# A change to a kernel

A Trainium2 kernel in raw Bass. Each change is traced through the code before it is run; then its result is given, and at the end why.

## The inputs

From the reference program:

~~~python
kernel_name = 'mk_gnn_resnorm_d2_gnn_r16_7d6266'
~~~

The reference program's inputs, by name, type and shape:

~~~text
x: float32 [6250, 128]
src: int32 [200000]
dst: int32 [200000]
edge_attr_64: float32 [200000, 64]
L0_gnn_W1: float32 [128, 128]
L0_gnn_b1: float32 [128]
L0_gnn_bn1_g: float32 [128]
L0_gnn_bn1_b: float32 [128]
L0_gnn_W: float32 [128, 128]
L0_gnn_bias: float32 [128]
L0_gnn_bn2_g: float32 [128]
L0_gnn_bn2_b: float32 [128]
L1_gnn_wq: float32 [128, 128]
L1_gnn_bq: float32 [128]
L1_gnn_wk: float32 [128, 128]
L1_gnn_bk: float32 [128]
L1_gnn_wv: float32 [128, 128]
L1_gnn_bv: float32 [128]
L1_gnn_we: float32 [64, 128]
L1_gnn_be: float32 [128]
L1_gnn_wo: float32 [128, 128]
L1_gnn_bo: float32 [128]
~~~

## The kernel

This version passes the check below. Parts that the changes do not touch are left out, as marked.

~~~python
from contextlib import ExitStack
import concourse.bass as bass
from concourse import mybir
FP32 = mybir.dt.float32
FP16 = mybir.dt.float16
BF16 = mybir.dt.bfloat16
I32 = mybir.dt.int32
I16 = mybir.dt.int16
ALU = mybir.AluOpType
ACT = mybir.ActivationFunctionType
AX = mybir.AxisListType
P = 128
N = 6250
E = 200000
D = 128
F = 64
HEADS = 8
DK = D // HEADS
# ... lines 19 to 21 left out
NB = -(-N // P)
NP = NB * P
NL = N - (NB - 1) * P
T = -(-E // P)
TF = E // P
# ... lines 27 to 30 left out
NW = N // WD
# ... lines 32 to 38 left out
WPP = 5
WT = 3
WE = WT * P
NWT = NW * WT
COVER = ((0, 7), (1, 10), (5, 10))
AT_LO, AT_CODE = 4384, 0
TW = 15
WP = NW // WPP
GT = 4
GE = GT * P
GP = 2 * P
NG = -(-(E // GP + 1 + NB) // 8) * 4
# ... lines 51 to 57 stand in the diff
OWN = 10
KT = TF // P
STEPS = [(KT * P, TF - KT * P)] + [(g * P + a, n) for g in range(KT) for a, n in ((0, 43), (43, 43), (86, 42))]
CH = 391
NCH = 4
TC = CH * NCH
BK = 50
WORDS = 8
GRAPH = sum(-(-n // WORDS) * WORDS for n in (TC, 2 * TC, RR * SG * REC))
LATE = 11 * D
CONV = (3 * NALL + 1, 6, 16, 4, 6 * NALL, 512, 3 * NB, REC) + 8 * (P,) + (P // 2, P // 2)
SMALL = sum(-(-n // WORDS) * WORDS for n in CONV)
# ... lines 70 to 76 left out
class Chain:
    def __init__(self, engine, sem, base=0):
        self.engine, self.sem, self.n, self.base = engine, sem, 0, base
    def link(self, ins):
        ins.then_inc(self.sem, 1)
        self.n += 1
        self.engine.wait_ge(self.sem, self.base + self.n)
        return ins
def column(of):
    return of.rearrange("(p c) -> p c", c=1)
class Kernel:
# ... lines 88 to 91 left out
    def sem(self, name):
        if name not in self.sems:
            self.sems[name] = self.stack.enter_context(self.nc.semaphore(name))
        return self.sems[name]
    def sb(self, name, shape, dt, stack=None):
        return (stack or self.stack).enter_context(self.nc.sbuf_tensor(name, shape, dt))
def build(nc, io, out, upto=9):
# ... lines 99 to 113 stand in the diff
        k.vecs = k.sb("vecs", [P, 4], FP32)
        k.thr = k.sb("thr", [P, WPP], FP32)
        k.wlo, k.wcode = (of[:, at:at + NWT].bitcast(FP16).rearrange("p (g j c o) -> p g j c o", j=WPP, c=WT, o=2)
                          for of, at in ((k.deg, AT_LO), (k.h, AT_CODE)))
        k.iota, k.identb = k.sb("iota_b", [P, P], BF16), k.sb("identb", [P, P], BF16)
        with ExitStack() as graph:
            k.pos = k.sb("pos", [P, TC], I32, graph)
            k.dl = k.sb("dl", [P, TC, 2], I32, graph)
            k.recs = k.sb("recs", [P, RR, SG, REC], FP32, graph)
            k.wqkv, k.bqkv = k.sb("wqkv", [P, 3, D], FP32, graph), k.sb("bqkv", [P, 4, D], FP32, graph)
            k.we = k.sb("we", [P, 2, D], FP32, graph)
            k.wo, k.bo = k.sb("wo", [P, D], FP32, graph), k.sb("bo", [P, D], FP32, graph)
            k.ticks, k.par = k.sb("ticks", [P, 3 * NALL + 1], FP32, graph), k.sb("par", [P, 6], FP32, graph)
            k.sc, k.isc = k.sb("sc", [P, 16], FP32, graph), k.sb("isc", [P, 4], I32, graph)
# ... lines 128 to 134 left out
            pool_prep, dve_prep, pe_prep, act_prep, sp_prep = prepare(k)
            pool_adj, dve_adj, pe_adj, act_adj, sp_adj = adjacency(k)
            dve_conv, pe_conv, act_conv, sp_conv = convolve(k)
        with ExitStack() as late:
# ... lines 139 to 145 stand in the diff
                dve_proj, pe_proj, act_proj, sp_proj = project(k, attention)
                pool_att, dve_att, pe_att, act_att, sp_att = attend(k)
        with ExitStack() as last:
            k.sb("attention_rest", [P, GRAPH + LATE + SMALL], FP32, last)
            dve_fin, pe_fin, act_fin, sp_fin = finish(k, out)
        with nc.Block() as block:
            @block.gpsimd
            def _(g):
# ... lines 154 to 157 left out
            def _(sp):
# ... lines 159 to 165 left out
            def _(pe):
# ... lines 167 to 173 left out
            def _(act):
# ... lines 175 to 181 left out
            def _(v):
# ... lines 183 to 189 left out
def prepare(k):
    nc = k.nc
    with ExitStack() as s:
        sb = lambda name, shape, dt: k.sb(name, shape, dt, s)
        src_n, dst_n = (sb(n, [P, TC], I32) for n in ("src_n", "dst_n"))
        i1 = sb("i1", [P, TC], I32)
        heads = k.h[:, NWT:NWT + TF].bitcast(I32)
# ... lines 197 to 204 left out
        at = sb("begins", [P, 4, WPP], FP32)
        ati = sb("ati", [P, 2, WPP], I32)
        below = sb("below", [P, WPP], FP32)
        found = sb("found", [P, 12], FP32)
# ... lines 209 to 222 left out
        zero = sb("zero", [P, TC], FP32)
# ... lines 224 to 227 left out
        gf = zero[0:1, 0:NPR + 1]
        tpl = k.deg[:, 0:TPL * REC].rearrange("p (k c) -> p k c", c=REC)
        io = k.io
        sem = k.sem
        got_s = sem("edges_s_loaded")
        got_n, consts = sem("edges_n_loaded"), sem("a_consts")
        TEMPLATE, COUNTING, ALL = 1, 2, 3
# ... lines 235 to 240 left out
        sums = sem("prep_sums")
# ... lines 242 to 246 left out
        PS = k.ps
# ... lines 248 to 250 left out
        def sp_prep(sp):
            sp.wait_ge(made, TAILS)
            sp.dma_start(src_n[:, 0:TF], io["src_cols"]).then_inc(got_s, 16)
            sp.dma_start(src_n[0:TE, TF:TF + 1], io["src"][full:E].rearrange("(p c) -> p c", c=1)).then_inc(got_s, 16)
            sp.dma_start(heads[0:WP, :], io["dst_cols"][0:1, :].broadcast_to([WP, TF])).then_inc(heads_loaded, 16)
            runs = lambda of: of[0:KT * P * P].rearrange("(g q p) -> q g p", q=P, p=P)
            into = lambda t: t[:, 0:KT * P].rearrange("q (g p) -> q g p", p=P)
# ... lines 258 to 269 stand in the diff
            nc.gpsimd.memset(zc[:, 49:50], 1.0)
            nc.gpsimd.iota(k.thr[:, :], [[WD, WPP]], base=0, channel_multiplier=WD * WPP, allow_small_or_imprecise_dtypes=True)
            nc.gpsimd.memset(zc[:, 113:114], 1.0).then_inc(consts, 1)
# ... lines 273 to 299 left out
            for j in range(WPP):
                nc.gpsimd.indirect_dma_start(out=rows[0:WP, j, :], out_offset=None, in_=io["dst"][0:full].rearrange("(t p) -> t p", p=P),
                                             in_offset=bass.IndirectOffsetOnAxis(ap=ati[0:WP, 0, j:j + 1], axis=0)).then_inc(rows_loaded, 16)
            g.wait_ge(index_known, 2)
            for of, to in (("src", wsrc), ("dst", wdst)):
                for j in range(WPP):
                    nc.gpsimd.indirect_dma_start(out=to[0:WP, j, :], out_offset=None, in_=io[of].rearrange("(e o) -> e o", o=1),
                                                 in_offset=bass.IndirectOffsetOnAxis(ap=ati[0:WP, 1, j:j + 1], axis=0)).then_inc(rows_loaded, 16)
        def dve_prep(v):
            ch = Chain(v, sem("a_dve_chain"))
# ... lines 310 to 335 left out
            R = 113
# ... lines 337 to 358 left out
            V.tensor_copy(ati[0:WP, 0, :], at[0:WP, 0, :]).then_inc(index_known, 1)
# ... lines 360 to 375 left out
            for j in range(WPP):
                L(V.tensor_scalar(junk[j % 2][0:WP, 0:P], rowf[0:WP, j, :], k.thr[0:WP, j:j + 1], None, ALU.is_lt, ALU.add,
                                  accum_out=at[0:WP, 1, j:j + 1]))
            L(V.scalar_tensor_tensor(at[0:WP, 2, :], at[0:WP, 0, :], float(P), at[0:WP, 1, :], ALU.mult, ALU.add))
            L(V.tensor_scalar(at[0:WP, 2, :], at[0:WP, 2, :], float(E - WE), None, ALU.min))
            V.tensor_copy(ati[0:WP, 1, :], at[0:WP, 2, :]).then_inc(index_known, 1)
# ... lines 382 to 388 stand in the diff
            v.wait_ge(placed, BK + 1)
            V.tensor_copy(k.pos[:, KT * P:TC], posf[:, KT * P:TC]).then_inc(sem("positions_ready"), 1)
            for x in range(KT // 4):
# ... lines 392 to 402 stand in the diff
            L(V.tensor_single_scalar(flat(codef).bitcast(I32), flat(wsrc), P - 1, ALU.bitwise_and))
            V.tensor_copy(flat(lof), flat(codef).bitcast(I32)).then_inc(halves_made, 1)
            L(V.tensor_single_scalar(flat(wsrc), flat(wsrc), 7, ALU.arith_shift_right))
# ... lines 406 to 418 left out
            V.tensor_reduce(found[0:WP, 9:10], found[0:WP, 6:6 + WT], AX.X, ALU.add).then_inc(made, 1)
            V.tensor_tensor(flat(codef), flat(codef), flat(wdst).bitcast(FP32), ALU.add).then_inc(halves_made, 1)
            for j in range(WPP):
                v.wait_ge(turned, WPP + j + 1)
# ... lines 423 to 433 stand in the diff
            nc.scalar.activation(sel[:, :, :], selc[:, :].rearrange("p (b o) -> p b o", o=1).broadcast_to([P, BK, P]), ACT.Copy).then_inc(sel_ready, 1)
            act.wait_ge(made, HEADS_F)
            for j in range(WPP):
                if j >= 2:
                    act.wait_ge(heads_counted, j - 1)
                nc.scalar.activation(junk[j % 2][0:WP, :], headf[0:WP, :], ACT.Sign, bias=below[0:WP, j:j + 1],
                                     accum_out=at[0:WP, 0, j:j + 1]).then_inc(heads_counted, 1)
            act.wait_ge(sums, GE_SUMMED)
            for j in range(WPP):
                act.wait_ge(turned, j + 1)
                nc.scalar.activation(k.wlo[:, :, j, :, :].rearrange("p g c o -> p c g o"), twice(PS, j), ACT.Copy).then_inc(taken, 1)
        def pe_prep(pe):
            pe.wait_ge(consts, COUNTING)
            pe.sem_inc(eqf_a, MS)
            pe.sem_inc(placed, 1)
            pe.sem_inc(ranked, 2)
            def count(b, slot, first=False):
# ... lines 451 to 484 left out
            for x in range(KT // 4):
                for y in range(4):
                    last = nc.tensor.transpose(PS[:, 4 + x, y * P:(y + 1) * P], posf[:, (4 * x + y) * P:(4 * x + y + 1) * P], k.ident[:, :])
                last.then_inc(sums, 1)
# ... lines 489 to 491 left out
            last.then_inc(sums, 1)
            def turn(of, n, j):
                for c in range(WT):
                    last = nc.tensor.transpose(PS[:, 4 + j % 4, c * WP:(c + 1) * WP], of[0:WP, j, c * P:(c + 1) * P], k.ident[0:WP, 0:WP])
                last.then_inc(turned, 1)
# ... lines 497 to 503 left out
            nc.tensor.matmul(PS[0:32, 3, 0:1], allones[0:WP, :], found[0:WP, 9:10], start=True, stop=True).then_inc(sums, 1)
        return pool_prep, dve_prep, pe_prep, act_prep, sp_prep
def adjacency(k):
    nc, sem, PS, io = k.nc, k.sem, k.ps, k.io
    DVE, PE, ACTE, SPE = mybir.EngineType.DVE, mybir.EngineType.PE, mybir.EngineType.Activation, mybir.EngineType.SP
    SL = 4
    PUT = 4
    STEP, TAKEN = 4, 6
# ... lines 512 to 518 stand in the diff
        onesq = k.onesq
        def block(q):
            return blk[:, 1 - q, :].rearrange("p (h d) -> p h d", h=NB)
        tail = blk[:, 1, 0:NB * BT]
        used = {"deg": 0, "h": AT_CODE + NWT}
        ends = {"deg": AT_LO, "h": NB * MW}
        def of(name, n):
            at, all_ = used[name], {"deg": k.deg, "h": k.h}[name]
# ... lines 527 to 543 left out
        consts = sem("b_consts")
        ready, done = sem("window_onehots"), sem("window_products")
# ... lines 546 to 555 left out
        src_c, dst_c, i1 = (tmp(TC).bitcast(I32) for _ in range(3))
        tmn, tmx, most, least, hf, df, wf = (tmp(TC) for _ in range(7))
        nat = tmp(22 * P).bitcast(I32)[0:71, :]
        nat_t = tmp(TE).bitcast(I32)[0:1, :]
        mm = tmp(2 * 22)[0:71, :].rearrange("p (r c) -> p r c", r=2)
# ... lines 561 to 575 left out
        def pool_adj(g):
# ... lines 577 to 581 left out
            nc.gpsimd.iota(wbase[:, :], [[1, NW]], base=0, channel_multiplier=0,
                           allow_small_or_imprecise_dtypes=True).then_inc(consts, 1)
# ... lines 584 to 589 left out
        def dve_adj(v):
# ... lines 591 to 594 left out
            v.wait_ge(sem("form_known"), 1)
# ... lines 596 to 601 left out
            def five(f, q):
# ... lines 603 to 608 left out
                for c, (least, end) in enumerate(COVER):
                    wide = (end - least) * HC
                    to = ohc[q][:, begin[c]:begin[c] + WPP * wide].rearrange("p (t x) -> p t x", t=WPP)
# ... lines 612 to 701 left out
            pe.wait_ge(sem("form_known"), 1)
# ... lines 703 to 771 left out
            act.wait_ge(sem("form_known"), 1)
# ... lines 773 to 825 left out
            sp.wait_ge(sem("form_known"), 1)
# ... lines 827 to 880 left out
    of = k.io["edge_attr_64"]
# ... lines 882 to 889 left out
    nc, sem = k.nc, k.sem
    G = nc.gpsimd
    loaded = [sem(f"rec_loaded{q}") for q in range(RR)]
    sent = [sem(f"rec_sent{q}") for q in range(RR)]
    copied = sem("rec_copied")
    total = [sum(n for s, (_, n) in enumerate(STEPS) if s % RR == q) for q in range(RR)]
# ... lines 896 to 928 left out
    G.indirect_dma_start(out=k.rec_d, out_offset=bass.IndirectOffsetOnAxis(ap=k.pos[0:TE, TF:TF + 1], axis=0),
                         in_=k.rec_tail[0:TE, :], in_offset=None).then_inc(sent[0], 16)
# ... lines 931 to 933 left out
    g.sem_inc(sem("records_placed"), 1)
def convolve(k):
    nc, sem, PS, io = k.nc, k.sem, k.ps, k.io
    with ExitStack() as s:
        sb = lambda name, shape, dt: k.sb(name, shape, dt, s)
# ... lines 939 to 942 left out
        ticks, par, sc, isc, stats, scr, dcol = k.ticks, k.par, k.sc, k.isc, k.stats, k.scr, k.dcol
# ... lines 944 to 953 left out
        loaded_w, loaded_x, consts = sem("c_weights_loaded"), [sem(f"x_t_loaded{c}") for c in range(4)], sem("c_consts")
# ... lines 955 to 960 left out
        u_ready, m_ready, hi_done, split = sem("u_ready"), sem("m_ready"), sem("m_hi"), sem("m_split")
# ... lines 962 to 970 left out
            def load(g, b, width, tail):
                for c in range(UN):
                    sp.wait_ge(a_free, g * UN + c + 1)
                    if tail:
                        src = k.a_d[1][0, :, c * UH * width:(c + 1) * UH * width]
                    else:
                        src = k.a_d[0][bass.ds(b, 1), :, c * UH * width:(c + 1) * UH * width].rearrange("b p c -> (b p) c")
                    sp.dma_start(adj[:, c, 0:UH * width], src).then_inc(a_loaded[c], 16)
# ... lines 979 to 1238 left out
BATCHES = [(t, min(4, NB - t)) for t in range(0, NB, 4)]
def normalise(k, v, ch, V, mv, rooted_sem, root_sem, x1):
    L = ch.link
# ... lines 1242 to 1245 left out
def project(k, stack):
    nc, sem, PS, io = k.nc, k.sem, k.ps, k.io
    if True:
        sb = lambda name, shape, dt: k.sb(name, shape, dt, stack)
        xin, wqkv, bqkv = k.xin, k.wqkv, k.bqkv
# ... lines 1251 to 1254 left out
        loaded, late, convolved = sem("x_loaded"), sem("late_weights"), sem("convolved")
# ... lines 1256 to 1301 left out
        def act_proj(act):
            A = nc.scalar
# ... lines 1304 to 1312 left out
            def evacuate(n):
                t, m = BATCHES[n]
                act.wait_ge(x1_turned, n + 1)
                A.activation(x1t[:, t * P:(t + m) * P], PS[:, 2 + n % 2, 0:m * P], ACT.Copy).then_inc(x1t_ready, 1)
# ... lines 1317 to 1323 left out
        def dve_proj(v):
            V = nc.vector
            ch = Chain(v, sem("d_dve_chain"))
# ... lines 1327 to 1347 left out
            def scales(g):
# ... lines 1349 to 1351 left out
                V.scalar_tensor_tensor(mv[:, a:e, 3], mv[:, a:e, 0], -1.0, mv[:, a:e, 2], ALU.mult, ALU.mult).then_inc(scaled, 1)
            v.wait_ge(late, LATE_ALL)
# ... lines 1354 to 1356 left out
            def bias(x):
# ... lines 1358 to 1363 left out
                V.tensor_tensor(kvs[:, n % 2, t % 4:t % 4 + m, :], PS[:, 4 + t % 4:4 + t % 4 + m, D:3 * D], spread(bkv, m), ALU.add).then_inc(biased, 1)
# ... lines 1365 to 1376 left out
            to_root(2, last)
            bias(2 * len(GROUPS[2]))
            scales(2)
# ... lines 1380 to 1505 stand in the diff
            whole = NB * MW // P * P
            A.activation(k.h[:, 0:whole].rearrange("p (a c) -> p a c", c=P),
                         k.ident[:, :].rearrange("p (a c) -> p a c", a=1).broadcast_to([P, whole // P, P]), ACT.Copy, scale=0.0)
# ... lines 1509 to 1572 stand in the diff
    with ExitStack() as s:
        sb = lambda name, shape, dt: k.sb(name, shape, dt, s)
        wo, bo = k.wo, k.bo
# ... lines 1576 to 1583 left out
        def sp_fin(sp):
            full = len(BATCHES) - 1
            for n, (t, m) in enumerate(BATCHES):
# ... lines 1587 to 1589 left out
                else:
                    sp.dma_start(out[t * P:N, :], x1[0:NL, t, :]).then_inc(stored, 16)
            sp.wait_ge(stored, 16 * len(BATCHES))
# ... lines 1593 to 1618 left out
        def dve_fin(v):
            V = nc.vector
            ch = k.links
# ... lines 1622 to 1624 left out
            def weigh(n):
                t, m = BATCHES[n]
                if n >= 2:
                    v.wait_ge(turned, n - 1)
                for x in range(m):
                    last = V.tensor_tensor(o[:, n % 2, x, :].rearrange("p (h d) -> p h d", d=DK), acc[:, t + x, 0:D].rearrange("p (h d) -> p h d", d=DK),
                                           inv[:, t + x, :].rearrange("p (h o) -> p h o", o=1).broadcast_to([P, HEADS, DK]), ALU.mult)
                last.then_inc(ready, 1)
# ... lines 1633 to 1659 left out
def kernel(**inputs):
# ... lines 1661 to 1670 left out
    for n, a in given.items():
        arrays[f"in_{n}"] = a
        io[n] = nc.dram_tensor(f"in_{n}", a.shape, _mybir.dt.from_np(a.dtype), kind="ExternalInput").ap()
# ... lines 1674 to 1677 left out
~~~

## The check

Each version is built for the chip and then run in the instruction-level simulator with its race detector on. The run must end, and the outputs must be finite and agree with the reference within bounds. A version can fail by a data race, a semaphore race, a deadlock, NaN or inf, wrong values, a read of memory that it has not written, or a refusal by the build. The simulator fills memory that was never written with NaN and refuses most reads of bytes that still belong to an earlier tile.

## Change 1, to the kernel above

~~~diff
--- before.py
+++ after.py
@@ -51,7 +51,16 @@
 NPR = 2 * NG
 REC = 68
 RD, RL = F, F + 1
-TPL = 13
+TPL = 16
+SPARE = 2
+QR = 4
+LOOPS = NG // QR + SPARE
+LEAD = 8
+PAIRS = 2 * QR * LOOPS
+Q_AT = LEAD + PAIRS + 8
+LONG_AT, GATHER_AT, WINDOW_AT, SHIFT_AT, ENDS_AT = Q_AT + 1, Q_AT + 2, Q_AT + 3, Q_AT + 4, Q_AT + 8
+WC3 = 3
+REACH = WC3 * P
 MW = D + HEADS
 RR = 2
 SG = 44
@@ -99,15 +108,15 @@
     k = Kernel(nc, io)
     with k.stack:
         dram = lambda name, shape, dt: nc.dram_tensor(name, shape, dt).ap()
-        k.rec_d = dram("records", (NG * GE, REC), FP32)
+        k.rec_d = dram("records", (QR * LOOPS * GE, REC), FP32)
         k.a_d = [dram("adj_full", (NBLK, P, NB * BD), FP16), dram("adj_tail", (1, P, NB * BT), FP16)]
         k.deg_d = dram("degrees", (NP,), FP32)
         k.root_d = dram("inverse_roots", (NP,), FP32)
         k.tmm_d = dram("tile_range", (2, TC), FP32)
         k.wtab_d = dram("window_table", (WP * TW,), I32)
-        k.kv_d = dram("kv_table", (NP, 2 * D), FP32)
+        k.kv_d = dram("kv_table", (NP + REACH, 2 * D), FP32)
         k.ps = k.stack.enter_context(nc.psum_tensor("ps", [P, 8, 512], FP32))
-        k.gb = k.sb("gb", [1, LEAD + NPR + 12], I32)
+        k.gb = k.sb("gb", [1, ENDS_AT], I32)
         k.ident = k.sb("ident", [P, P], FP32)
         k.deg = k.sb("deg", [P, NP], FP32)
         k.h = k.sb("h", [P, NB * MW], FP32)
@@ -139,7 +148,13 @@
             k.rec = k.sb("rec", [P, 4, GT, REC], FP32, late)
             k.kv = k.sb("kv", [P, 4, GT, 2 * D], FP32, late)
             k.ohf, k.msg = k.sb("ohf", [P, 4, GT, P], FP32, late), k.sb("msg", [P, 4, GT, MW], FP32, late)
-            k.sb("graph_rest", [P, GRAPH + LATE + SMALL - 4 * GT * (REC + 2 * D + P + MW)], FP32, late)
+            HOT = 2 * WC3 * P
+            k.hot = k.sb("hot", [P, 2, WC3, P], FP32, late)
+            k.reld, k.rowno, k.dcol2 = k.sb("relative", [P, P], FP32, late), k.sb("row_numbers", [P, 8], FP32, late), k.sb("dst_cols", [P, 8], FP32, late)
+            k.sb("graph_rest", [P, GRAPH - 4 * GT * (REC + 2 * D + P + MW) - HOT - P - 16 + LATE], FP32, late)
+            k.kvw = k.sb("kv_windows", [P, 2, WC3, 2 * D], FP32, late)
+            k.starts = k.sb("window_starts", [1, 2 * LOOPS + 4], I32, late)
+            k.sb("small_rest", [P, SMALL - 2 * WC3 * 2 * D - 2 * LOOPS - 4], FP32, late)
             k.xin = k.sb("x_rows", [P, NB, D], FP32, late)
             with ExitStack() as attention:
                 k.qn = k.sb("qn", [P, NB, D], FP32, attention)
@@ -258,12 +273,15 @@
             sp.dma_start(into(dst_n), runs(io["dst"])).then_inc(got_n, 16)
             sp.dma_start(dst_n[:, KT * P:TF], io["dst_cols"][:, KT * P:TF]).then_inc(got_n, 16)
             sp.dma_start(dst_n[0:TE, TF:TF + 1], io["dst"][full:E].rearrange("(p c) -> p c", c=1)).then_inc(got_n, 16)
+            sp.wait_ge(consts, ALL)
+            sp.dma_start(k.kv_d[NP:NP + REACH, :].rearrange("(c p) f -> p c f", p=P),
+                         zero[:, 0:WC3 * 2 * D].rearrange("p (c f) -> p c f", c=WC3)).then_inc(sem("kv_tail_cleared"), 16)
             sp.wait_ge(made, SOURCE_BLOCKS)
             sp.dma_start(into(src_n), runs(io["src"])).then_inc(got_n, 16)
         def pool_prep(g):
             ch = Chain(g, poolch)
             ch.link(nc.gpsimd.memset(tpl, 0.0))
-            nc.gpsimd.memset(tpl[:, :, RL:RL + 1], -1.0).then_inc(consts, 1)
+            nc.gpsimd.memset(tpl[:, :, RL:RL + 1].bitcast(BF16), -1.0).then_inc(consts, 1)
             ch.link(nc.gpsimd.memset(zc[:], 0.0))
             nc.gpsimd.iota(bcol[:, :], [[1, BK + 4]], base=0, channel_multiplier=0, allow_small_or_imprecise_dtypes=True)
             nc.gpsimd.iota(bcol_down[:, :], [[-1, BK]], base=BK - 1, channel_multiplier=0, allow_small_or_imprecise_dtypes=True)
@@ -382,7 +400,7 @@
             v.wait_ge(got_n, 64)
             V.tensor_copy(k.dl[:, :, 0], dst_n[:, :])
             L(V.tensor_single_scalar(i1[:, :], src_n[:, :], P - 1, ALU.bitwise_and))
-            L(V.tensor_copy(k.dl[:, :, 1].bitcast(FP32), i1[:, :]))
+            L(V.tensor_copy(k.dl[:, :, 1:2].bitcast(BF16), i1[:, :].rearrange("p (c o) -> p c o", o=1).broadcast_to([P, TC, 2])))
             with v.Fori(4, (BK - 2) // MS) as i:
                 for q in range(MS):
                     place(i * MS + (q + 2), (q + 2) % MS)
@@ -392,11 +410,12 @@
                 v.wait_ge(sums, TURNED + x + 1)
                 V.tensor_copy(k.pos[:, x * 4 * P:(x + 1) * 4 * P], PS[:, 4 + x, :]).then_inc(sem("positions_ready"), 1)
             v.wait_ge(sums, GE_SUMMED)
+            v.wait_ge(sem("kv_tail_cleared"), 16)
             L(V.tensor_scalar(gf[0:1, 0:NPR].rearrange("p (a c) -> p a c", a=2), PS[0:1, 0:2, 0:NG], float(NB - 1), None, ALU.min))
             V.tensor_copy(k.gb[0:1, LEAD:LEAD + NPR], gf[0:1, 0:NPR])
             L(V.tensor_scalar(gf[0:1, NPR:NPR + 1], gf[0:1, NPR:NPR + 1], 0.125, 0.4375, ALU.mult, ALU.add))
             L(V.tensor_scalar(gf[0:1, NPR:NPR + 1], gf[0:1, NPR:NPR + 1], RNE, RNE, ALU.add, ALU.subtract))
-            V.tensor_copy(k.gb[0:1, LEAD + NPR + 8:LEAD + NPR + 9], gf[0:1, NPR:NPR + 1])
+            V.tensor_copy(k.gb[0:1, Q_AT:Q_AT + 1], gf[0:1, NPR:NPR + 1])
             v.wait_ge(rows_loaded, 48 * WPP)
             flat = lambda t: t[0:WP, :, :].rearrange("p j c -> p (j c)")
             wi = lof[:, :, :].rearrange("p j c -> p (j c)").bitcast(I32)
@@ -423,11 +442,12 @@
                 V.tensor_copy(k.wcode[:, :, j, :, :].rearrange("p g c o -> p c g o"), twice(PS, j)).then_inc(taken, 1)
             v.wait_ge(sums, FOUND_SUMMED)
             L(V.tensor_scalar(found[0:1, 10:11], PS[0:1, 3, 0:1], float(E), None, ALU.not_equal))
-            V.tensor_copy(k.gb[0:1, LEAD + NPR + 9:LEAD + NPR + 10], found[0:1, 10:11]).then_inc(sem("form_known"), 1)
+            V.tensor_copy(k.gb[0:1, LONG_AT:LONG_AT + 1], found[0:1, 10:11]).then_inc(sem("form_known"), 1)
         def act_prep(act):
             act.wait_ge(consts, TEMPLATE)
             act.wait_ge(got_s, 32)
-            reps = NG * GE // (P * TPL)
+            reps = QR * LOOPS * GE // (P * TPL)
+            assert reps * P * TPL == QR * LOOPS * GE
             act.dma_start(k.rec_d.rearrange("(p r k) c -> p r (k c)", p=P, k=TPL),
                           tpl.rearrange("p k c -> p (k c)").rearrange("p (o x) -> p o x", o=1).broadcast_to([P, reps, TPL * REC])).then_inc(filled, 16)
             act.wait_ge(consts, ALL)
@@ -512,7 +532,7 @@
     GB = BW // WPP
     BEG, NTH, BEF = 0, WPP, 2 * WPP
     XP = X_PARTS
-    LONG = LEAD + NPR + 9
+    LONG = LONG_AT
     with ExitStack() as s:
         sb = lambda name, shape, dt: k.sb(name, shape, dt, s)
         blk = sb("blk", [P, 2, NB * BD], FP16)
@@ -1380,126 +1400,212 @@
             for x in range(2 * len(GROUPS[2]) + 1, len(pairs)):
                 bias(x)
         return dve_proj, pe_proj, act_proj, sp_proj
-LEAD = 8
 def attend(k):
     nc, sem, PS, io = k.nc, k.sem, k.ps, k.io
-    R, S = 4, 2
+    R, S = QR, 2
     with ExitStack() as s:
         sb = lambda name, shape, dt: k.sb(name, shape, dt, s)
         rec, kv, we, iota, identb = k.rec, k.kv, k.we, k.iota, k.identb
+        hot, reld, rowno, dcol2, kvw = k.hot, k.reld, k.rowno, k.dcol2, k.kvw
         oh, ohf, msg = sb("oh", [P, S, GT, P], BF16), k.ohf, k.msg
         oht = sb("oht", [P, S, GT, P], FP32)
         at = sb("at", [P, S, GT // 2, P], FP32)
         att = sb("att", [P, S, GT, F], FP32)
         kq = sb("kq", [P, S, GT, D], FP32)
-        sc = sb("scores", [P, S, GT * HEADS], FP32)
+        sc = k.xin[:, 0, 0:S * GT * HEADS].rearrange("p (s c) -> p s c", s=S)
         acc = k.h[:, :].rearrange("p (t c) -> p t c", c=MW)
-        T_OH, T_AT = [PS[:, b, 0:256].bitcast(BF16) for b in range(S)], [PS[:, b, 256:512] for b in range(S)]
+        ends = kvw[0:1, :, :, :].rearrange("p t c f -> p (t c f)")
+        word = lambda e: ends[:, e * 4 * LOOPS:(e + 1) * 4 * LOOPS].rearrange("p (i t w) -> p i t w", t=2, w=2)
+        work = lambda n: kq[0:1, 0, n, :].rearrange("p c -> p c")
+        T_OH, T_AT = PS[:, 0, 0:256].bitcast(BF16), PS[:, 0, 256:512]
+        KVB = PS[:, 1, :].rearrange("p (t x c) -> p t x c", t=2, x=2)
+        DIFF = PS[:, 6:8, 2 * MW:2 * MW + P]
         consts, convolved, turned_h = sem("e_consts"), sem("convolved"), sem("h_turned")
         kv_stored = [sem("kv_stored0"), sem("kv_stored1")]
         rl, kl = [sem(f"group_loaded{q}") for q in range(R)], [sem(f"kv_gathered{q}") for q in range(R)]
         names = ("packed", "onehot", "onehot_f", "turned", "evacuated", "queried", "scored", "weighed", "messages", "summed", "added_first", "added", "gated")
         S_ = {n: sem("e_" + n) for n in names}
+        ends_loaded, split_known = sem("tile_ends_loaded"), sem("split_known")
+        windows_loaded, differences, windows_hot, expanded, keys_out = (sem("w_" + n) for n in ("loaded", "differences", "hot", "expanded", "keys_out"))
+        pair_gathered = sem("w_pair_gathered")
         AHEAD = 8
         done = lambda eng, n, g: eng.wait_ge(S_[n], g + 1 + AHEAD)
         before = lambda eng, n, g, back: eng.wait_ge(S_[n], g + 1 + AHEAD - back)
         ENG = mybir.EngineType
-        def quads_on(engine):
-            return nc.values_load(k.gb[0:1, LEAD + NPR + 8:LEAD + NPR + 9], engines=(engine,), min_val=E // GE // R, max_val=NG // R)
+        most = NG // R
+        def count_of(engine, at, low, high):
+            return nc.values_load(k.gb[0:1, at:at + 1], engines=(engine,), min_val=low, max_val=high)
+        def in_table(eng, g, shift):
+            return nc.s_assert_within(eng.snap(g + shift), 0, R * LOOPS) if type(g) is not int else g
         def blocks_of(engine, first):
             _, b = nc.values_load_multi_w_load_instructions(
                 k.gb[0:1, bass.ds(first * 2 + LEAD, 2 * R)], engines=(engine,), min_val=0, max_val=NB - 1,
                 skip_runtime_bounds_check_because="the program has clamped them")
             return [b[2 * x:2 * x + 2] for x in range(R)]
-        def steps(eng, engine, ops, *block_ops):
-            assert all(n <= R for _, n in ops)
-            back = {w: n for w, n in ops}
-            block_op = block_ops[0] if block_ops else None
-            quads = quads_on(engine)
-            def one(g0, q, b, exists):
-                for what, n in ops:
+        def steps(eng, engine, ops, of_windows):
+            back = {what: n for what, n, _ in ops}
+            lags = [n for _, n, takes in ops if takes]
+            lag = lags[0] if lags else None
+            if of_windows:
+                base = eng.snap(count_of(engine, GATHER_AT, SPARE, most) * R)
+                shift = eng.snap(count_of(engine, SHIFT_AT, 0, most) * R)
+            else:
+                base, shift = 0, 0
+            def one(g0, x0, q, b, exists):
+                for what, n, takes in ops:
                     if exists(q - n):
-                        args = (g0 + (q - n), (q - n) % R) + ((b(q - n),) if what in block_ops else ())
-                        what(*args)
-            if block_op:
-                first = blocks_of(engine, 0)
+                        what(g0 + (q - n), x0 + (q - n), (q - n) % R, of_windows, *(b(q - n) if takes else ()))
+            if lags:
+                first = blocks_of(engine, in_table(eng, base, shift))
             for q in range(R):
-                one(0, q, (lambda x: first[x]) if block_op else None, lambda x: x >= 0)
-            with eng.Fori(1, quads) as i:
-                g0 = eng.snap(i * R)
-                if block_op:
-                    n = back[block_op]
-                    b = blocks_of(engine, g0 - n)
+                one(base, 0, q, (lambda x: first[x]) if lags else None, lambda x: x >= 0)
+            if not of_windows:
+                eng.wait_ge(split_known, 1)
+            count = count_of(engine, WINDOW_AT, SPARE, most) if of_windows else count_of(engine, GATHER_AT, SPARE, most)
+            with eng.Fori(1, count) as i:
+                x0 = eng.snap(i * R)
+                g0 = eng.snap(base + x0) if of_windows else x0
+                if lags:
+                    b = blocks_of(engine, in_table(eng, g0, shift) - lag)
                 for q in range(R):
-                    one(g0, q, (lambda x: b[x + n]) if block_op else None, lambda x: True)
-            g0 = eng.snap(quads * R)
+                    one(g0, x0, q, (lambda x: b[x + lag]) if lags else None, lambda x: True)
+            x0 = eng.snap(count * R)
+            g0 = eng.snap(base + x0) if of_windows else x0
+            t0 = in_table(eng, g0, shift) if lags else 0
             for q in range(max(back.values())):
-                if block_op and q < back[block_op]:
-                    last = blocks_of(engine, g0 + (q - back[block_op]))
-                one(g0, q, lambda x: last[0], lambda x: x < 0)
+                if lags and q < lag:
+                    last = blocks_of(engine, t0 + (q - lag))
+                one(g0, x0, q, lambda x: last[0], lambda x: x < 0)
         def sp_att(sp):
-            quads = quads_on(ENG.SP)
             sp.wait_ge(sem("records_placed"), 1)
+            heads = k.rec_d.rearrange("(i t p) c -> i t p c", t=R * GT, p=P)
+            for e, row in enumerate((0, P - 1)):
+                sp.dma_start(word(e), heads[:, 2:4, row, RD:RL + 1].rearrange("(o i) t w -> o i t w", o=1).bitcast(FP32)).then_inc(ends_loaded, 16)
             def load(row, q):
-                sp.dma_start(rec[:, q, :, :].rearrange("p (a j) c -> p a (j c)", a=2),
-                             k.rec_d[bass.ds(row, GE), :].rearrange("(a p j) c -> p a (j c)", a=2, j=2)).then_inc(rl[q], 16)
+                if q:
+                    sp.dma_start(rec[:, q, :, :].rearrange("p (a j) c -> p a (j c)", a=2),
+                                 k.rec_d[bass.ds(row, GE), :].rearrange("(a p j) c -> p a (j c)", a=2, j=2)).then_inc(rl[q], 16)
+                else:
+                    sp.dma_start(rec[:, 0, 0:2, :].rearrange("p j c -> p (j c)"),
+                                 k.rec_d[bass.ds(row, GP), :].rearrange("(p j) c -> p (j c)", j=2)).then_inc(rl[0], 16)
+                    sp.dma_start(rec[:, 0, 2:4, :],
+                                 k.rec_d[bass.ds(row + GP, GP), :].rearrange("(t p) c -> p t c", t=2)).then_inc(rl[0], 16)
+            def reload(g, row, q):
+                seen = sp.snap(g + (1 + AHEAD - R))
+                sp.wait_ge(S_["onehot"], seen)
+                sp.wait_ge(S_["packed"], seen)
+                sp.wait_ge(S_["scored"], seen)
+                load(row, q)
             for q in range(R):
                 load(q * GE, q)
-            with sp.Fori(1, quads) as i:
+            sp.wait_ge(split_known, 1)
+            gathered = count_of(ENG.SP, GATHER_AT, SPARE, most)
+            with sp.Fori(1, gathered) as i:
+                g0 = sp.snap(i * R)
                 for q in range(R):
-                    seen, row = sp.snap(i * R + (q + 1 + AHEAD - R)), sp.snap((i * R + q) * GE)
-                    sp.wait_ge(S_["onehot"], seen)
-                    sp.wait_ge(S_["packed"], seen)
-                    sp.wait_ge(S_["scored"], seen)
-                    load(row, q)
+                    reload(g0 + q, sp.snap((g0 + q) * GE), q)
+            base = sp.snap(gathered * R)
+            shift = count_of(ENG.SP, SHIFT_AT, 0, most)
+            windows = count_of(ENG.SP, WINDOW_AT, SPARE, most)
+            sp.wait_ge(kv_stored[0], 16 * ((len(BATCHES) + 1) // 2))
+            sp.wait_ge(kv_stored[1], 16 * (len(BATCHES) // 2))
+            sp.wait_ge(sem("kv_tail_cleared"), 16)
+            with sp.Fori(0, windows) as i:
+                g0 = sp.snap(base + i * R)
+                t0 = nc.s_assert_within(sp.snap(gathered + shift + i), 0, LOOPS - 1)
+                for q in range(R):
+                    reload(g0 + q, sp.snap((t0 * R + q) * GE), q)
+                    if q == 0:
+                        sp.wait_ge(expanded, sp.snap(i * R + AHEAD))
+                        for t in range(2):
+                            start = nc.values_load(k.starts[0:1, bass.ds(t0 * 2 + t, 1)], engines=(ENG.SP,), min_val=0, max_val=N - 1)
+                            sp.dma_start(kvw[:, t, :, :], k.kv_d[bass.ds(start, REACH), :].rearrange("(c p) f -> p c f", p=P)).then_inc(windows_loaded, 16)
         def pool_att(g_):
             G = nc.gpsimd
+            G.iota(rowno[:, 0:WC3], [[P, WC3]], base=0, channel_multiplier=1, allow_small_or_imprecise_dtypes=True).then_inc(sem("row_numbers_made"), 1)
             g_.wait_ge(kv_stored[0], 16 * ((len(BATCHES) + 1) // 2))
             g_.wait_ge(kv_stored[1], 16 * (len(BATCHES) // 2))
             for n in ("messages", "gated"):
                 g_.sem_inc(S_[n], AHEAD)
-            quads = quads_on(ENG.Pool)
-            with g_.Fori(0, quads) as i:
+            def gather(g, q, of_windows):
+                before(g_, "messages", g, R)
+                g_.wait_ge(rl[q], (g if type(g) is int else g - q) * (16 // R) + 16 if q else g * (32 // R) + 32)
+                g_.sem_inc(S_["gated"], 1)
+                half = of_windows and q == 0
+                for j in range(2 if half else GT):
+                    G.indirect_dma_start(out=kv[:, q, j, :], out_offset=None, in_=k.kv_d,
+                                         in_offset=bass.IndirectOffsetOnAxis(ap=rec[:, q, j, RD:RD + 1].bitcast(I32), axis=0)).then_inc(pair_gathered if half else kl[q], 16)
+            for q in range(R):
+                before(g_, "messages", q, R)
+                g_.wait_ge(rl[q], 16 if q else 32)
+                g_.sem_inc(S_["gated"], 1)
+                for j in range(GT):
+                    G.indirect_dma_start(out=kv[:, q, j, :], out_offset=None, in_=k.kv_d,
+                                         in_offset=bass.IndirectOffsetOnAxis(ap=rec[:, q, j, RD:RD + 1].bitcast(I32), axis=0)).then_inc(kl[q], 16)
+            g_.wait_ge(split_known, 1)
+            gathered = count_of(ENG.Pool, GATHER_AT, SPARE, most)
+            with g_.Fori(1, gathered) as i:
                 for q in range(R):
-                    g = g_.snap(i * R + q)
-                    before(g_, "messages", g, R)
-                    g_.wait_ge(rl[q], 16 * (i + 1))
-                    g_.sem_inc(S_["gated"], 1)
-                    for j in range(GT):
-                        G.indirect_dma_start(out=kv[:, q, j, :], out_offset=None, in_=k.kv_d,
-                                             in_offset=bass.IndirectOffsetOnAxis(ap=rec[:, q, j, RD:RD + 1].bitcast(I32), axis=0)).then_inc(kl[q], 16)
+                    gather(g_.snap(i * R + q), q, False)
+            base = g_.snap(gathered * R)
+            with g_.Fori(0, count_of(ENG.Pool, WINDOW_AT, SPARE, most)) as i:
+                for q in range(R):
+                    gather(g_.snap(base + i * R + q), q, True)
         def pe_att(pe):
             mm = nc.tensor.matmul
             pe.wait_ge(sem("qkv_biased"), (NB + 1) // 2)
             for n in ("turned", "queried", "summed"):
                 pe.sem_inc(S_[n], AHEAD)
-            def turn(g, q):
+            pe.sem_inc(differences, AHEAD)
+            pe.sem_inc(expanded, AHEAD)
+            def turn(g, x, q, of_windows):
                 done(pe, "onehot", g)
                 done(pe, "packed", g)
-                before(pe, "evacuated", g, S)
+                before(pe, "evacuated", g, 1)
                 for j in range(GT):
-                    nc.tensor.transpose(T_OH[q % S][:, j * P:(j + 1) * P], oh[:, q % S, j, :], identb[:, :])
+                    nc.tensor.transpose(T_OH[:, j * P:(j + 1) * P], oh[:, q % S, j, :], identb[:, :])
                 for j in range(GT // 2):
-                    last = nc.tensor.transpose(T_AT[q % S][:, j * P:(j + 1) * P],
+                    last = nc.tensor.transpose(T_AT[:, j * P:(j + 1) * P],
                                                att[:, q % S, 2 * j:2 * j + 2, :].rearrange("p j f -> p (j f)"), k.ident[:, :])
                 last.then_inc(S_["turned"], 1)
-            def query(g, q, b):
+                if of_windows and q == 0:
+                    pe.wait_ge(windows_hot, x + AHEAD)
+                    for t in range(2):
+                        last = mm(DIFF[:, t, :], dcol2[:, t:t + 1].broadcast_to([P, P]), reld[:, :], start=True, stop=True)
+                    last.then_inc(differences, R)
+            def query(g, x, q, of_windows, *b):
                 done(pe, "evacuated", g)
                 before(pe, "scored", g, S)
                 for j in range(GT):
                     mm(PS[:, 2 + q % S, j * P:(j + 1) * P], oht[:, q % S, j, :],
                        k.qn[:, bass.ds(b[j // 2], 1), :].rearrange("p a c -> p (a c)"), start=True, stop=True)
-                for j in range(GT):
-                    last = mm(PS[:, 4 + q % S, j * P:(j + 1) * P], at[:, q % S, j // 2, :], we[:, j % 2, :], start=True, stop=True)
+                pair = we[:, :, :].rearrange("p j c -> p (j c)")
+                if not (of_windows and q == 0):
+                    for a in range(GT // 2):
+                        last = mm(PS[:, 4 + q % S, a * 2 * P:(a + 1) * 2 * P], at[:, q % S, a, :], pair, start=True, stop=True)
+                    last.then_inc(S_["queried"], 1)
+                    return
+                mm(PS[:, 4 + q % S, 0:2 * P], at[:, q % S, 0, :], pair, start=True, stop=True)
+                before(pe, "messages", g, R)
+                pe.wait_ge(windows_loaded, x * (32 // R) + 32)
+                pe.wait_ge(windows_hot, x + R + AHEAD)
+                for t in range(2):
+                    for c in range(WC3):
+                        last = mm(KVB[:, t, :, :].rearrange("p x c -> p (x c)"), hot[:, t, c, :], kvw[:, t, c, :], start=c == 0, stop=False,
+                                  skip_group_check=True)
+                    if t:
+                        last.then_inc(expanded, R)
+                    last = mm(KVB[:, t, 0, :], at[:, q % S, 1, :], we[:, t, :], start=False, stop=True, skip_group_check=True)
                 last.then_inc(S_["queried"], 1)
-            def sums(g, q):
+            def sums(g, x, q, of_windows):
                 done(pe, "messages", g)
                 done(pe, "onehot_f", g)
                 before(pe, "added", g, S)
                 for j in range(GT):
                     last = mm(PS[:, 6 + q % S, j // 2 * MW:(j // 2 + 1) * MW], ohf[:, q, j, :], msg[:, q, j, :], start=(j % 2 == 0), stop=(j % 2 == 1))
                 last.then_inc(S_["summed"], 1)
-            steps(pe, ENG.PE, ((sums, 4), (turn, 0), (query, 1)), query)
+            for of_windows in (False, True):
+                steps(pe, ENG.PE, ((sums, 4, False), (turn, 0, False), (query, 1, True)), of_windows)
         def act_att(act):
             A = nc.scalar
             act.wait_ge(turned_h, len(BATCHES))
@@ -1509,64 +1615,135 @@
             A.activation(k.h[:, whole:], k.ident[:, 0:NB * MW - whole], ACT.Copy, scale=0.0).then_inc(consts, 1)
             for n in ("packed", "onehot_f", "evacuated", "weighed"):
                 act.sem_inc(S_[n], AHEAD)
-            def pack(g, q):
-                act.wait_ge(rl[q], 16 * ((g - q) // R + 1) if type(g) is int else (g - q) * (16 // R) + 16)
+            act.sem_inc(keys_out, AHEAD)
+            def pack(g, x, q, of_windows):
+                act.wait_ge(rl[q], (g if type(g) is int else g - q) * (16 // R) + 16 if q and type(g) is not int else 16 if q else g * (32 // R) + 32)
                 before(act, "turned", g, S)
+                if of_windows and q == 0:
+                    act.wait_ge(differences, x + AHEAD)
+                    A.activation(dcol2[:, 0:2], rec[:, 0, 2:4, RD].bitcast(I32), ACT.Copy)
                 A.activation(att[:, q % S, :, :], rec[:, q, :, 0:F], ACT.Copy).then_inc(S_["packed"], 1)
-            def evacuate(g, q):
+            def evacuate(g, x, q, of_windows):
                 done(act, "turned", g)
                 before(act, "queried", g, S)
-                A.activation(oht[:, q % S, :, :].rearrange("p j c -> p (j c)"), T_OH[q % S], ACT.Copy)
-                A.activation(at[:, q % S, :, :].rearrange("p j c -> p (j c)"), T_AT[q % S], ACT.Copy).then_inc(S_["evacuated"], 1)
+                A.activation(oht[:, q % S, :, :].rearrange("p j c -> p (j c)"), T_OH, ACT.Copy)
+                A.activation(at[:, q % S, :, :].rearrange("p j c -> p (j c)"), T_AT, ACT.Copy).then_inc(S_["evacuated"], 1)
                 before(act, "summed", g, R)
                 A.activation(ohf[:, q, :, :], oh[:, q % S, :, :], ACT.Copy).then_inc(S_["onehot_f"], 1)
-            def weigh(g, q):
+            def keys(g, x, q, of_windows):
+                if not (of_windows and q == 0):
+                    return
+                done(act, "queried", g)
+                before(act, "scored", g, S)
+                A.activation(kq[:, q % S, 2:4, :], KVB[:, :, 0, :], ACT.Copy).then_inc(keys_out, R)
+            def weigh(g, x, q, of_windows):
                 done(act, "scored", g)
                 before(act, "summed", g, R)
                 A.activation(msg[:, q, :, D:MW], sc[:, q % S, :].rearrange("p (j h) -> p j h", h=HEADS), ACT.Exp,
                              scale=DK ** -0.5).then_inc(S_["weighed"], 1)
-            steps(act, ENG.Activation, ((pack, 0), (evacuate, 1), (weigh, 2)))
+            for of_windows in (False, True):
+                steps(act, ENG.Activation, ((pack, 0, False), (evacuate, 1, False), (keys, 2, False), (weigh, 2, False)), of_windows)
         def dve_att(v):
             V = nc.vector
             chain = sem("e_dve_chain")
             v.wait_ge(consts, 2)
             v.sem_inc(chain, AHEAD)
+            v.sem_inc(windows_hot, AHEAD)
             for n in ("onehot", "scored", "added_first", "added"):
                 v.sem_inc(S_[n], AHEAD)
-            def onehots(g, q):
-                v.wait_ge(rl[q], 16 * (g // R + 1) if type(g) is int else (g - q) * (16 // R) + 16)
+            def split():
+                ch = Chain(v, sem("split_chain"))
+                L = ch.link
+                f = [kq[0:1, n // 2, 2 * (n % 2):2 * (n % 2) + 2, :].rearrange("p j c -> p (j c)")[:, 0:2 * LOOPS].rearrange("p (i t) -> p i t", t=2)
+                     for n in range(4)]
+                one = [sc[0:1, 0, n:n + 1] for n in range(8)]
+                flat = lambda t: t.rearrange("p i t -> p (i t)")
+                v.wait_ge(sem("records_placed"), 1)
+                V.tensor_copy(reld[:, :], k.ident[:, :])
+                L(V.memset(one[6], 0.0))
+                L(V.tensor_scalar(reld[0:1, :], k.ident[0:1, :], 1.0, None, ALU.subtract))
+                v.wait_ge(ends_loaded, 32)
+                V.tensor_copy(k.starts[0:1, 0:2 * LOOPS].rearrange("p (i t) -> p i t", t=2), word(0)[:, :, :, 0].bitcast(I32))
+                V.tensor_copy(f[0], word(0)[:, :, :, 0].bitcast(I32))
+                V.tensor_copy(f[1], word(1)[:, :, :, 0].bitcast(I32))
+                L(V.tensor_scalar(f[2], word(1)[:, :, :, 1], -0.5, None, ALU.is_lt))
+                L(V.scalar_tensor_tensor(flat(f[1]), flat(f[2]), float(N), flat(f[1]), ALU.mult, ALU.add))
+                L(V.tensor_tensor(flat(f[1]), flat(f[1]), flat(f[0]), ALU.subtract))
+                L(V.tensor_scalar(f[2], word(0)[:, :, :, 1], -0.5, None, ALU.is_gt))
+                L(V.scalar_tensor_tensor(flat(f[3]), flat(f[1]), REACH - 0.5, flat(f[2]), ALU.is_gt, ALU.mult))
+                L(V.tensor_reduce(one[0], flat(f[3]), AX.X, ALU.add))
+                L(V.tensor_single_scalar(one[1], one[0], 0.5, ALU.is_lt))
+                L(V.tensor_copy(one[2], k.gb[0:1, Q_AT:Q_AT + 1]))
+                L(V.tensor_scalar(one[3], one[2], -1.0, float(SPARE), ALU.mult, ALU.add))
+                L(V.tensor_tensor(one[3], one[3], one[1], ALU.mult))
+                L(V.tensor_tensor(one[4], one[3], one[2], ALU.add))
+                V.tensor_copy(k.gb[0:1, GATHER_AT:GATHER_AT + 1], one[4])
+                L(V.tensor_scalar(one[5], one[2], float(2 * SPARE), None, ALU.subtract))
+                L(V.tensor_tensor(one[5], one[5], one[1], ALU.mult))
+                L(V.tensor_scalar(one[5], one[5], float(SPARE), None, ALU.add))
+                V.tensor_copy(k.gb[0:1, WINDOW_AT:WINDOW_AT + 1], one[5])
+                L(V.tensor_scalar(one[6], one[1], -1.0, 1.0, ALU.mult, ALU.add))
+                L(V.tensor_scalar(one[7], one[2], -1.0, float(most), ALU.mult, ALU.add))
+                L(V.tensor_tensor(one[7], one[7], one[6], ALU.mult))
+                V.tensor_copy(k.gb[0:1, SHIFT_AT:SHIFT_AT + 1], one[7]).then_inc(split_known, 1)
+            def onehots(g, x, q, of_windows):
+                v.wait_ge(rl[q], (g - q) * (16 // R) + 16 if q and type(g) is not int else 16 if q else g * (32 // R) + 32)
                 before(v, "turned", g, S)
                 before(v, "onehot_f", g, S)
-                for j in range(GT):
-                    last = V.tensor_scalar(oh[:, q % S, j, :], iota[:, :], rec[:, q, j, RL:RL + 1], None, ALU.is_equal)
-                last.then_inc(S_["onehot"], 1)
-            def score(g, q):
+                V.tensor_tensor(oh[:, q % S, :, :].rearrange("p j (x o) -> p j x o", o=2),
+                                iota[:, :].rearrange("p (j x o) -> p j x o", j=1, o=2).broadcast_to([P, GT, P // 2, 2]),
+                                rec[:, q, :, RL:RL + 1].bitcast(BF16).rearrange("p j (x o) -> p j x o", x=1).broadcast_to([P, GT, P // 2, 2]),
+                                ALU.is_equal).then_inc(S_["onehot"], 1)
+            def compare(g, x, q, of_windows):
+                if not (of_windows and q == 0):
+                    return
+                v.wait_ge(differences, x + R + AHEAD)
+                v.wait_ge(expanded, x + AHEAD)
+                V.tensor_tensor(hot[:, :, :, :], DIFF.rearrange("p t (c e) -> p t c e", c=1).broadcast_to([P, 2, WC3, P]),
+                                rowno[:, 0:WC3].rearrange("p (t c e) -> p t c e", t=1, e=1).broadcast_to([P, 2, WC3, P]),
+                                ALU.is_equal).then_inc(windows_hot, R)
+            def score(g, x, q, of_windows):
                 ch = Chain(v, chain, g * 2 + AHEAD)
                 done(v, "queried", g)
-                v.wait_ge(kl[q], 16 * GT if type(g) is int else (g - q) * (16 * GT // R) + 16 * GT)
-                ch.link(V.tensor_tensor(kq[:, q % S, :, :], kv[:, q, :, 0:D], PS[:, 4 + q % S, :].rearrange("p (j c) -> p j c", c=D), ALU.add))
-                ch.link(V.tensor_tensor(kq[:, q % S, :, :].rearrange("p j c -> p (j c)"), kq[:, q % S, :, :].rearrange("p j c -> p (j c)"),
-                                        PS[:, 2 + q % S, :], ALU.mult))
+                if of_windows and q == 0:
+                    v.wait_ge(pair_gathered, x * (32 // R) + 32)
+                else:
+                    v.wait_ge(kl[q], (g - q) * (16 * GT // R) + 16 * GT)
+                to, e, by = kq[:, q % S, :, :], PS[:, 4 + q % S, :].rearrange("p (j c) -> p j c", c=D), PS[:, 2 + q % S, :].rearrange("p (j c) -> p j c", c=D)
+                if of_windows and q == 0:
+                    ch.link(V.tensor_tensor(to[:, 0:2, :], kv[:, q, 0:2, 0:D], e[:, 0:2, :], ALU.add))
+                    v.wait_ge(keys_out, x + R + AHEAD)
+                else:
+                    ch.link(V.tensor_tensor(to, kv[:, q, :, 0:D], e, ALU.add))
+                ch.link(V.tensor_tensor(to, to, by, ALU.mult))
                 before(v, "weighed", g, S)
                 V.tensor_reduce(sc[:, q % S, :], kq[:, q % S, :, :].rearrange("p j (h d) -> p (j h) d", d=DK), AX.X, ALU.add).then_inc(S_["scored"], 1)
-            def message(g, q):
+            def message(g, x, q, of_windows):
                 done(v, "weighed", g)
-                for j in range(GT):
-                    last = V.tensor_tensor(msg[:, q, j, 0:D].rearrange("p (h d) -> p h d", d=DK),
-                                           kv[:, q, j, D:2 * D].rearrange("p (h d) -> p h d", d=DK),
-                                           msg[:, q, j, D:MW].rearrange("p (h o) -> p h o", o=1).broadcast_to([P, HEADS, DK]), ALU.mult)
-                last.then_inc(S_["messages"], 1)
-            def add_first(g, q, b):
+                def weigh(to, of):
+                    return V.tensor_tensor(to[:, :, 0:D].rearrange("p j (h d) -> p j h d", d=DK), of.rearrange("p j (h d) -> p j h d", d=DK),
+                                           to[:, :, D:MW].rearrange("p j (h o) -> p j h o", o=1).broadcast_to([P, to.shape[1], HEADS, DK]), ALU.mult)
+                if of_windows and q == 0:
+                    weigh(msg[:, q, 0:2, :], kv[:, q, 0:2, D:2 * D])
+                    weigh(msg[:, q, 2:4, :], KVB[:, :, 1, :]).then_inc(S_["messages"], 1)
+                else:
+                    weigh(msg[:, q, :, :], kv[:, q, :, D:2 * D]).then_inc(S_["messages"], 1)
+            def add_first(g, x, q, of_windows, *b):
                 done(v, "summed", g)
                 before(v, "added", g, 1)
                 to = acc[:, bass.ds(b[0], 1), :].rearrange("p a c -> p (a c)")
                 V.tensor_tensor(to, to, PS[:, 6 + q % S, 0:MW], ALU.add).then_inc(S_["added_first"], 1)
-            def add_second(g, q, b):
+            def add_second(g, x, q, of_windows, *b):
                 done(v, "added_first", g)
                 to = acc[:, bass.ds(b[1], 1), :].rearrange("p a c -> p (a c)")
                 V.tensor_tensor(to, to, PS[:, 6 + q % S, MW:2 * MW], ALU.add).then_inc(S_["added"], 1)
-            steps(v, ENG.DVE, ((onehots, 0), (add_first, 4), (score, 2), (add_second, 4), (message, 3)), add_first, add_second)
-            v.wait_ge(S_["added"], v.snap(quads_on(ENG.DVE) * R + AHEAD))
+            split()
+            v.wait_ge(sem("row_numbers_made"), 1)
+            for of_windows in (False, True):
+                steps(v, ENG.DVE, ((onehots, 0, False), (compare, 1, False), (add_first, 4, True), (score, 2, False), (add_second, 4, True),
+                                   (message, 3, False)), of_windows)
+            total = v.snap((count_of(ENG.DVE, GATHER_AT, SPARE, most) + count_of(ENG.DVE, WINDOW_AT, SPARE, most)) * R + AHEAD)
+            v.wait_ge(S_["added"], total)
         return pool_att, dve_att, pe_att, act_att, sp_att
 def finish(k, out):
     nc, sem, PS, io = k.nc, k.sem, k.ps, k.io
~~~

### Trace

1. Hunks in diff order.
 - Constants: `TPL` 13 to 16, with `LOOPS`, `Q_AT` to `ENDS_AT`, and `REACH` = 384.
 - `rec_d`, `kv_d` and `gb` are enlarged.
 - SBUF `late`: `hot`, `reld`, `rowno`, `dcol2`, `kvw` and `starts` are carved from padding.
 - `sp_prep` zeroes 384 rows past `NP` in `kv_d`, with a new semaphore `kv_tail_cleared`.
 - `RL` becomes a pair of bf16 values, both in the template and in `dl`.
 - `gf` waits for the clearing. `Q_AT` and `LONG_AT` are renamed slots.
 - `attend`: `T_OH`/`T_AT` now use bank 0 only, `KVB` takes bank 1, and `DIFF` takes columns 272:400 of banks 6 and 7. A gather phase is followed by a window phase, `split()` sets the counts, and scores move into `k.xin`.

2. Sizes. E // GP = 781, so NG = ceil(831/8)*4 = 416 and LOOPS = 106. `rec_d` has 4*106*512 = 217088 rows, and P*TPL = 2048 gives reps = 106 exactly, so the assert holds. PAIRS = 848, Q_AT = 864, ENDS_AT = 872. `tpl` takes 1088 of 6272 columns of `deg`.

3. Late layout. GRAPH = 1568 + 3128 + 5984 = 10680 words. The ring takes 9408, then 768 + 128 + 16, leaving 360 + LATE for `graph_rest`. `kvw` (1536) and `starts` (216) then sit on SMALL, and `small_rest` takes the remainder. Every piece is a multiple of 8 words, so `x_rows` keeps its address and the weights in LATE stay covered.

4. Could `rowno`, written by Pool before its `kv_stored` waits, hit live `recs`? It lies at words 10304 to 10311, inside `recs` (4696 to 10680). The printed end of record placement is `g.sem_inc(sem("records_placed"), 1)` on the same queue. The waits just before it are left out, so nothing is concluded against it. `kvw` over SMALL is first written by SP after `records_placed`. What SP waited for in its projection part is also left out.

5. Is `zero` read by DMA while `gf` overwrites it? The DMA reads columns 0:768. The first overwrite of `gf[0:1, 0:NPR]` follows `v.wait_ge(sem("kv_tail_cleared"), 16)`. The possibly earlier write of column 832 lies outside the columns read. This closes.

6. Table indices. When no tile is long, GATHER = 2 and WINDOW = Q − 2, with shift 0. Otherwise GATHER = Q, WINDOW = 2 and shift = 104 − Q, so the window quads are 104 and 105, which hold only template records. The largest epilogue read starts at first = 424 − 1: 423*2 + 8 + 8 = 862, at most 872. The lowest is −4*2 + 8 = 0. Initialisation of pairs past 832 is in left-out lines.

7. bf16 pair. −1.0 twice is 0xBF80BF80, about −1.002 as fp32, so `is_lt` −0.5 finds template rows. Values 0 to 127 are exact in bf16. The new `onehots` compares [P, 4, 64, 2] with three free dimensions per operand, which matches the 3-D tensor-tensor layout that the Trainium skill gives in its page on scalar operands.

8. Window arithmetic. `reld` is the identity with 1 subtracted from row 0, so DIFF[p, e] = dst_e − dst_0, and 0 at e = 0. `hot` compares that with c*128 + p, and `kvw` row (p, c) is start + c*128 + p. Template rows give a negative difference and no match, or row 0 with a zero one-hot. The last `kv_d` row is at most 6249 + 383 = 6632, below 6656. Is the write of `reld` row 0 after the full copy ordered? The linked `memset` between them is waited for on the same engine.

9. `KVB` in bank 1. For t = 0, three matmuls (start at c = 0) are followed by `we` with start=False. Then t = 1 starts and clears the bank's bits. Nothing later accumulates into t = 0, so its data stands. ACT reads it after `queried`. DVE reads it in `message` after `weighed`, which follows `scored`, which followed `keys_out`. PE rewrites it only after `before(pe, "messages", g, R)`. This closes, bank included.

10. Counts. `rl[0]` gets 32 per quad, and the wait is `g * 8 + 32`. `pair_gathered` and `windows_loaded` get 32 per window quad, waited as `x * 8 + 32`. `expanded`, `windows_hot`, `differences` and `keys_out` rise by 4 from 8. In window quad 0, SP waits for 8, `compare` waits for `differences` 12, and `query` waits for `windows_hot` 12. All are reached in order: turn(g), compare(g), query(g), keys(g), score(g). No cycle appears. `split_known` comes from DVE after the SP end loads, which in `sp_att` wait only for `records_placed`.

11. Bank 0 with a single transposition buffer: turn(g) waits `before(pe, "evacuated", g, 1)`, and evacuate(g − 1) needs only turned(g − 1) and older results. This closes without a cycle.

12. `DIFF`, banks 6 and 7. Does anything keep PE's write apart from DVE's reads of the sums? For a middle window group g with q = 0, PE issues sums(g − 4) into bank 6, then turn(g), which ends with `mm(DIFF[:, t, :], ...)` into banks 6 and 7. Its waits are onehot(g), packed(g), evacuated(g − 1) and `windows_hot` at x + 8. DVE in that iteration runs onehots(g) first, then add_first(g − 4), score(g − 2) and add_second(g − 4). Both adds read `PS[:, 6, ...]`, and both come after onehot(g). No wait on `added` for g − 4 precedes the DIFF write: sums(g − 4) waited only for added(g − 6).

13. The reverse direction. compare(g) runs on DVE in iteration g + 1 and reads DIFF from banks 6 and 7. PE in iteration g + 1 begins with sums(g − 3) into bank 7, which waits for messages(g − 3), given by DVE in iteration g, before compare(g). It also waits for added(g − 5), which is earlier still. So PE may write bank 7 columns 0:272 while DVE reads bank 7 columns 272:400. No semaphore links them.

14. Do the disjoint columns settle it? The bytes never overlap, and `start=True` clears only bits. Yet the Trainium skill's PSUM page states that two engines on one bank and quadrant at once raise a collision even at disjoint columns, and that the guard must be by bank. All 128 partitions are used, so the quadrants coincide. By that rule steps 12 and 13 are unordered bank conflicts, recurring in every window quad.

15. Remaining places. `sc` in `k.xin` block 0 is used after projection by DVE and ACT; later readers of `xin` are not printed. Rows N to NP of `kv_d` enter the window product, and their stores are left out too. Neither supports a fault.

16. Weighing. Counts, indices, window arithmetic and waits all close. What stays open is `DIFF` sharing banks 6 and 7 with the sums, with no order against `add_first`, `add_second` or the next `sums`. Values would agree if the conflict were judged by bytes alone, which leaves a fair chance of passing. Judged by bank, a conflict between PE and DVE is expected first, in the window phase.

Verdict before the run: it fails with a data race (chance of passing: 45 in 100).

### Result

The version failed with a data race.

~~~text
PsumBankConflict: PSUM bank conflict (core 0): DVE READ(ps) and the earlier PE WRITE(ps) both use PSUM bank 6, partitions 0-31, and nothing orders them: the earlier instruction is PE instruction #10129 and engine DVE is only synchronized with PE instructions through #10122.
Prior Instruction I-28860 :  PE Matmult wait:S[w_hot]>=R[PE_tmp_28857] out=[dt.float32@ps_set+3344:[[4096, 128], [1, 128]]] in=[dt.float32@relative_set:[[128, 128], [1, 128]], dt.float32@dst_cols_set:[[8, 128], [0, 128]]] start_tensor_calc=True stop_tensor_calc=True tile_size=(128, 128) tile_position=(0, 0) 
Current Instruction I-33774 : DVE TensorTensor out=[dt.float32@h_set:R[DVE_tmp_33779][[6664, 128], [1, 136]]] in=[dt.float32@h_set:R[DVE_tmp_33779][[6664, 128], [1, 136]], dt.float32@ps_set+3072:[[4096, 128], [1, 136]]] op=AluOpType.add  update:S[e_added_first]++1
~~~

## Trying a fix

Step 12 found it: the PE write at ps+3344 is column 272 of bank 6, `DIFF`, and the DVE read at ps+3072 is `add_first`. Step 13's reverse case shares the cure: `DIFF` moves to bank 4's idle half, ordered by `scored` and `windows_hot`.

~~~diff
--- before.py
+++ after.py
@@ -1420,5 +1420,5 @@
         T_OH, T_AT = PS[:, 0, 0:256].bitcast(BF16), PS[:, 0, 256:512]
         KVB = PS[:, 1, :].rearrange("p (t x c) -> p t x c", t=2, x=2)
-        DIFF = PS[:, 6:8, 2 * MW:2 * MW + P]
+        DIFF = PS[:, 4, 2 * P:4 * P].rearrange("p (t e) -> p t e", t=2)
         consts, convolved, turned_h = sem("e_consts"), sem("convolved"), sem("h_turned")
         kv_stored = [sem("kv_stored0"), sem("kv_stored1")]
@@ -1571,4 +1571,5 @@
                 if of_windows and q == 0:
                     pe.wait_ge(windows_hot, x + AHEAD)
+                    before(pe, "scored", g, S)
                     for t in range(2):
                         last = mm(DIFF[:, t, :], dcol2[:, t:t + 1].broadcast_to([P, P]), reld[:, :], start=True, stop=True)
@@ -1586,8 +1587,8 @@
                     last.then_inc(S_["queried"], 1)
                     return
+                pe.wait_ge(windows_hot, x + R + AHEAD)
                 mm(PS[:, 4 + q % S, 0:2 * P], at[:, q % S, 0, :], pair, start=True, stop=True)
                 before(pe, "messages", g, R)
                 pe.wait_ge(windows_loaded, x * (32 // R) + 32)
-                pe.wait_ge(windows_hot, x + R + AHEAD)
                 for t in range(2):
                     for c in range(WC3):
~~~

The `scored` wait puts the `DIFF` write after score(g - 2), bank 4's previous reader; the moved `windows_hot` wait puts query(g) after compare(g). Banks 6 and 7 return to the sums alone. Neither wait needs work that PE issues later, so no cycle appears, and no count changes. The first run stopped in the first window quad, so a later fault in the window path or in the finish may still be hidden. Chance of passing: 80 in 100.

The patched version passed the check.

The run confirms that the bank conflict is gone and that the window phase ends with agreeing values; the patched version was not run on a chip. The patch cures the fault by moving `DIFF` from banks 6 and 7 to bank 4, with two added orders there: `DIFF` now waits for score(g − 2), and the bank 4 product for compare(g). "puts query(g) after compare(g)" is too wide: the bank 2 products of `query` are still issued before that wait. "The first run stopped in the first window quad" is false: the reported PE write waits on `w_hot` against a register, while in the first window quad `x` is the constant 0. The write is therefore from the loop, in the second window quad or later. Neither the `scored` wait nor the moved `windows_hot` wait was tested alone.

## Why change 1 failed

The deciding rule is that of the Trainium skill's PSUM page: accesses by two engines are kept apart by bank and quadrant, so disjoint columns do not help. In `attend` before the change only `sums` wrote banks 6 and 7, and `before(pe, "added", g, S)` held it behind the DVE reads. The product into `DIFF` had no such wait.

On a chip the fault would do harm too whenever the accesses overlap: the same page states that a TensorE write and a VectorE read of one bank and quadrant collide even at disjoint columns.

The trace in hindsight. The forecast before the first run was right. Step 12 decided it, with step 14 supplying the bank rule.

Step 7 is false in "about −1.002 as fp32": 0xBF80BF80 is −(1 + 49024/8388608), about −1.0058; the −0.5 test still holds. Step 6 is false in "The lowest is −4*2 + 8 = 0": the loops start at 1, so the smallest `first` is 4 − 4 = 0, which gives index 8. Step 14 is false in "recurring in every window quad": in the first one both pairs are ordered. The `DIFF` write waits for that group's onehot, which DVE makes after every add of the gather phase, and the next `sums` waits for that group's message, which DVE makes after `compare`. The conflicts begin with the second window quad.

The result settles step 16's doubt whether the bank or the bytes count. Step 13's second pair, `compare` reading bank 7 against the next `sums`, is real by the printed waits, though the message does not name it; the patched version lacks it, since `DIFF` has left that bank. Steps 4, 6 and 15 left points to lines not printed.

To carry over. When a change parks a new matmul output in spare columns of a PSUM bank, list every other read and write of that whole bank, in the quadrants that the product covers, and find the semaphore that orders each against the new product and its reader wherever the two are on different engines; disjoint columns do not count.
